# A change to a kernel

A Trainium2 kernel in Tile for eight cores. Each change is traced through the code before it is run; then its result is given, and at the end why.

## The inputs

From the reference program:

~~~python
kernel_name = 'mk_seq_preln_d1_jaxref_r8_61f6dc'
_drawn_inputs = setup_float32
def setup_float32(seed: int=0):
    np.random.seed(seed)
    _w = jnp.asarray
    def _L0_attn_setup():
        import jax, jax.numpy as jnp
        import numpy as np
        N_HEADS = 16
        HEAD_DIM = 64
        ROPE_THETA = 10000.0
        EPS = 1e-06
        def _rmsnorm(x, w):
            rms = jnp.sqrt(jnp.mean(jnp.square(x), axis=-1, keepdims=True) + EPS)
            return x / rms * w
        def _rope(x, cos, sin):
            x1, x2 = jnp.split(x, 2, axis=-1)
            return jnp.concatenate([x1 * cos - x2 * sin, x1 * sin + x2 * cos], axis=-1)
        key = jax.random.key(0)
        ks = jax.random.split(key, 3)
        B, T, C = (2, 256, 128)
        x = jax.random.normal(ks[0], (B, T, C), dtype=jnp.float32)
        wqkv = jax.random.normal(ks[1], (3 * N_HEADS * HEAD_DIM, C), dtype=jnp.float32) * C ** (-0.5)
        wo = jax.random.normal(ks[2], (C, N_HEADS * HEAD_DIM), dtype=jnp.float32) * (N_HEADS * HEAD_DIM) ** (-0.5)
        q_norm_w = jnp.ones((HEAD_DIM,), dtype=jnp.float32)
        k_norm_w = jnp.ones((HEAD_DIM,), dtype=jnp.float32)
        return {'x': x, 'wqkv': wqkv, 'wo': wo, 'q_norm_w': q_norm_w, 'k_norm_w': k_norm_w}
    _L0_attn_in = _L0_attn_setup()
    def _L0_ffn_setup():
        import math
        import jax, jax.numpy as jnp
        import numpy as np
        NUM_EXPERTS = 16
        TOP_K = 2
        CAPACITY_FACTOR = 1.25
        key = jax.random.key(0)
        k1, k2, k3, k4 = jax.random.split(key, 4)
        d, dff, E = (128, 512, NUM_EXPERTS)
        x = jax.random.normal(k1, (4, 256, d), dtype=jnp.float32)
        router_w = jax.random.normal(k2, (E, d), dtype=jnp.float32) * d ** (-0.5)
        router_b = jnp.zeros((E,), dtype=jnp.float32)
        w1 = jax.random.normal(k3, (E, d, dff), dtype=jnp.float32) * 0.02
        b1 = jnp.zeros((E, dff), dtype=jnp.float32)
        w2 = jax.random.normal(k4, (E, dff, d), dtype=jnp.float32) * 0.02
        b2 = jnp.zeros((E, d), dtype=jnp.float32)
        return {'x': x, 'router_w': router_w, 'router_b': router_b, 'w1': w1, 'b1': b1, 'w2': w2, 'b2': b2}
    _L0_ffn_in = _L0_ffn_setup()
    _d = {'L0_attn_x': _L0_attn_in['x'], 'L0_attn_wqkv': _L0_attn_in['wqkv'], 'L0_attn_wo': _L0_attn_in['wo'], 'L0_attn_q_norm_w': _L0_attn_in['q_norm_w'], 'L0_attn_k_norm_w': _L0_attn_in['k_norm_w'], 'L0_ffn_router_w': _L0_ffn_in['router_w'], 'L0_ffn_router_b': _L0_ffn_in['router_b'], 'L0_ffn_w1': _L0_ffn_in['w1'], 'L0_ffn_b1': _L0_ffn_in['b1'], 'L0_ffn_w2': _L0_ffn_in['w2'], 'L0_ffn_b2': _L0_ffn_in['b2']}
    _x0 = _d['L0_attn_x']
    _d['L0_attn_x'] = jax.random.normal(jax.random.fold_in(jax.random.key(0), 1), (8, 512, 128), dtype=_x0.dtype)
    del _x0
    return _d
def setup_float32(seed=0):
    import zlib
    import numpy as np
    out = dict(_drawn_inputs(seed))
    spreads = {'L0_attn_q_norm_w': (1.0, 0.2),
     'L0_attn_k_norm_w': (1.0, 0.2),
     'L0_ffn_router_b': (0.0, 0.294),
     'L0_ffn_b1': (0.0, 0.455),
     'L0_ffn_b2': (0.0, 0.1)}
    factors = {}
    for name, (base, spread) in spreads.items():
        noise = np.random.default_rng([zlib.crc32(name.encode()), seed]).standard_normal(out[name].shape)
        drawn = base * np.exp(spread * noise) if base else spread * noise
        out[name] = jnp.asarray(drawn.astype(out[name].dtype))
    for name, factor in factors.items():
        out[name] = (out[name] * factor).astype(out[name].dtype)
    return out
def setup_inputs():
    return {k: jnp.asarray(v).astype(jnp.bfloat16) for k, v in setup_float32(0).items()}
~~~

## The kernel

This version passes the check below. Parts that the changes do not touch are left out, as marked.

~~~python
import numpy as np
import ml_dtypes
import concourse.bass as bass
import concourse.tile as tile
from concourse import mybir
BF = mybir.dt.bfloat16
F32 = mybir.dt.float32
I32 = mybir.dt.int32
ALU = mybir.AluOpType
ACTF = mybir.ActivationFunctionType
AX = mybir.AxisListType
T, C, H, D, E, F = 512, 128, 16, 64, 16, 512
NT = T // 128
CAP = 640
LIMIT = 60.0
def input_shard_spec():
    return {"L0_attn_x": (("core_a", "core_b", "hbm"), None, None)}
def _consts():
    p = np.arange(128)
    ident = np.eye(128)
    blk = (p[:, None] // 32 == p[None, :] // 32) / 64.0
    tri = (p[None, :] >= p[:, None]).astype(np.float64)
    su = (p[:, None] < p[None, :]).astype(np.float64)
    ones = np.ones((128, 128))
    ind = (p[:, None] // 32 == np.arange(4)[None, :]) / 64.0
    pad = np.zeros((128, 4))
    io = np.broadcast_to(np.repeat(np.where(p < BS, 1.0 + p, -0.5), 4)[None, :], (128, 512))
    inv = 1.0 / 10000.0 ** (np.arange(0, 64, 2, dtype=np.float32) / 64)
    fr = np.arange(T, dtype=np.float32)[None, :] * inv[p % 32][:, None]
    allc = np.concatenate([ident, blk, tri, su, ones, ind, pad, np.cos(fr), np.sin(fr), io], 1)
    return allc.astype(ml_dtypes.bfloat16)
ND = 2
BS = 64
NI = 2
NTH = 512 // BS - 1
NOV = 1024 // (BS + 1)
def _fconsts():
    p = np.arange(128)
    thr = np.where(p[:, None] < ND, 1e9, BS * np.arange(1.0, NTH + 1)[None, :])
    return np.concatenate([thr, np.broadcast_to(np.arange(NOV)[None, :], (128, NOV)), p[:, None]], 1).astype(np.float32)
def kernel(tc: tile.TileContext, ins: dict, outs: list) -> None:
    nc = tc.nc
    x, wqkv, wo = ins["L0_attn_x"], ins["L0_attn_wqkv"], ins["L0_attn_wo"]
# ... lines 44 to 47 left out
    cb_d = nc.inline_tensor(_consts(), name="kconst_bf")
    rm_d = nc.inline_tensor(np.tril(np.ones((8, 8), np.float32), -1), name="kconst_rank")
    fc_d = nc.inline_tensor(_fconsts(), name="kconst_f32")
    from contextlib import ExitStack
    ET = mybir.EngineType
    with ExitStack() as st:
        cp = st.enter_context(tc.sbuf_pool(name="const", bufs=1))
        wks = ExitStack()
        wk = wks.enter_context(tc.sbuf_pool(name="work", bufs=2))
        st.enter_context(tc.manual_schedule(engines={ET.PE, ET.Activation, ET.DVE, ET.Pool}))
        ps = ExitStack()
        ps_s = ps.enter_context(tc.psum_pool(name="ps_s", bufs=2))
        ps_o = ps.enter_context(tc.psum_pool(name="ps_o", bufs=1))
        ps_m = ps.enter_context(tc.psum_pool(name="ps_m", bufs=2))
        V, S, P, X = nc.vector, nc.scalar, nc.gpsimd, nc.tensor
        zt = cp.tile([128, 512], BF, name="zt")
        V.memset(zt[:], 0.0)
        def warm(n):
            pw = ps_m.tile([128, 512], F32, name="m")
            for _ in range(n):
                X.matmul(pw[:], zt[:, 0:128], zt[:], start=True, stop=True)
        warm(8)
        xs = cp.tile([128, NT, C], BF, name="xs")
        nc.sync.dma_start(out=xs[:], in_=x.rearrange("b (p j) c -> p (b j) c", j=NT))
        wrow = cp.tile([4, 32], BF, name="wrow")
        S.dma_start(out=wrow[0:2, :], in_=qw.rearrange("(h i) -> h i", h=2))
        S.dma_start(out=wrow[2:4, :], in_=kw.rearrange("(h i) -> h i", h=2))
        S.preload_act_table_set("natural_log_exp_and_others")
        cb = cp.tile([128, 648], BF, name="cb")
        nc.sync.dma_start(out=cb[:], in_=cb_d[:, 0:648])
        wqk = cp.tile([128, 4, 2, 2, C], BF, name="wqk")
        def load_qk(g):
            for n in range(2):
                for h in range(2):
                    src = wqkv[1024 * n + 256 * g:1024 * n + 256 * g + 256, :].rearrange("(j h i) c -> h j i c", j=4, h=2)[h]
                    nc.sync.dma_start(out=wqk[:, g, n, h, :], in_=src)
        load_qk(0)
        cs = cp.tile([128, 1024], BF, name="cs")
        nc.sync.dma_start(out=cs[:], in_=cb_d[:, 648:648 + 1024])
        wvs = cp.tile([128, 8, C], BF, name="wvs")
        nc.sync.dma_start(out=wvs[:], in_=wqkv[2048:3072, :].rearrange("(n p) c -> p n c", p=128))
        for g in range(1, 4):
            load_qk(g)
        wosb = cp.tile([128, 8, 128], BF, name="wosb")
        nc.sync.dma_start(out=wosb[:], in_=wo.rearrange("c (n e) -> c n e", e=128))
        b1sb = cp.tile([64, 128], BF, name="b1sb")
        nc.sync.dma_start(out=b1sb[:], in_=b1.rearrange("e (k f) -> (e k) f", f=128))
        fc = cp.tile([128, NTH + NOV + 1], F32, name="fc")
        nc.sync.dma_start(out=fc[:], in_=fc_d[:, :])
        io = cp.tile([128, 512], BF, name="io")
        nc.sync.dma_start(out=io[:], in_=cb_d[:, 1672:2184])
        thr, iov, icol = fc[:, 0:NTH], fc[:, NTH:NTH + NOV], fc[:, NTH + NOV:NTH + NOV + 1]
        rwsb = cp.tile([16, C], BF, name="rwsb")
        nc.sync.dma_start(out=rwsb[:], in_=rw[:, :])
        rbs = cp.tile([128, E], BF, name="rbs")
        nc.sync.dma_start(out=rbs[:], in_=rb.rearrange("(o e) -> o e", o=1).broadcast_to([128, E]))
        b2sb = cp.tile([16, 128], BF, name="b2sb")
        nc.sync.dma_start(out=b2sb[:], in_=b2[:, :])
        w1sb = cp.tile([128, E, F], BF, name="w1sb")
        w2sb = cp.tile([128, E, 4, C], BF, name="w2sb")
        for q in range(4):
            nc.sync.dma_start(out=w1sb[:, 4 * q:4 * q + 4], in_=w1.rearrange("e d f -> d e f")[:, 4 * q:4 * q + 4])
            nc.sync.dma_start(out=w2sb[:, 4 * q:4 * q + 4], in_=w2.rearrange("e (k p) d -> p e k d", p=128)[:, 4 * q:4 * q + 4])
        ident, blk, tri, su, ones = (cb[:, 128 * i:128 * i + 128] for i in range(5))
        cos, sin = cs[:, 0:512], cs[:, 512:1024]
        pid = nc.gpsimd.partition_id()
        rmask = cp.tile([128, 8], F32, name="rmask")
        nc.gpsimd.dma_start(out=rmask[:], in_=rm_d[bass.ds(pid, 1), :].broadcast_to([128, 8]))
        va = cp.tile([128, NT, H, 65], BF, name="va")
        P.memset(va[:, :, :, 64:65], 1.0)
        st6 = wk.tile([128, NT, 6], F32, name="l1st")
        mv = wk.tile([128, NT, 2], F32, name="l1mv")
        rs = wk.tile([128, NT], F32, name="l1rs")
# ... lines 121 to 124 left out
        S.activation(out=rs[:], in_=mv[:, :, 1], func=ACTF.Ln, bias=1e-5)
        S.activation(out=rs[:], in_=rs[:], func=ACTF.Exp, scale=-0.5)
        wexp = cp.tile([4, 4, 32], BF, name="wexp")
        V.tensor_copy(wexp[:], wrow[:].unsqueeze(1).broadcast_to([4, 4, 32]))
        wf = cp.tile([128, 4], F32, name="wf")
        pr = ps_m.tile([128, 4], F32, name="m")
        X.matmul(pr[:], wexp[:].rearrange("k j i -> k (j i)"), ident[0:4, 0:4], start=True, stop=True)
        xn = cp.tile([128, NT, C], BF, name="xn")
        for t in range(NT):
            (V if t < 3 else P).tensor_scalar(out=xn[:, t, :], in0=xs[:, t, :], scalar1=mv[:, t, 0:1], scalar2=rs[:, t:t + 1], op0=ALU.subtract, op1=ALU.mult)
        S.copy(wf[:], pr[:])
        tab = cp.tile([128, 4, 2, 512], BF, name="tab")
        def table(eng, i):
            tr, hf = ((cos, 0), (sin, 1), (sin, 0), (cos, 1))[i]
            for n in range(2):
                eng.tensor_scalar(out=tab[:, i, n, :], in0=tr, scalar1=wf[:, 2 * n + hf:2 * n + hf + 1], scalar2=0.125 if n == 0 else 1.0, op0=ALU.mult, op1=ALU.mult)
        wqT = cp.tile([128, 4, 2, 2, 128], BF, name="wqT")
        def trans_qk(g, evac):
            pw = ps_m.tile([128, 512], BF, name="m")
            for n in range(4):
                X.transpose(pw[:, 128 * n:128 * n + 128], wqk[:, g, n // 2, n % 2, :], ident)
            evac(wqT[:, g].rearrange("c n h m -> c (n h m)"), pw[:])
        xT = cp.tile([128, T], BF, name="xT")
        pt = ps_m.tile([128, 512], BF, name="m")
# ... lines 149 to 156 left out
        wvT = cp.tile([128, 1024], BF, name="wvT")
        def trans_v(b, evac):
            pw = ps_m.tile([128, 512], BF, name="m")
            for n in range(4):
                X.transpose(pw[:, 128 * n:128 * n + 128], wvs[:, 4 * b + n, :], ident)
            evac(wvT[:, 512 * b:512 * b + 512], pw[:])
        def v_proj(t, b, evac):
            pv = ps_m.tile([128, 512], F32, name="m")
            X.matmul(pv[:], xT[:, 128 * t:128 * t + 128], wvT[:, 512 * b:512 * b + 512], start=True, stop=True)
            evac(va[:, t, 8 * b:8 * b + 8, 0:64], pv[:].rearrange("p (h d) -> p h d", d=64))
        woT = cp.tile([128, 8, 128], BF, name="woT")
        rwT = cp.tile([128, 16], BF, name="rwT")
        b1T = cp.tile([128, 64], F32, name="b1T")
        def trans_wo(b, evac):
            pw = ps_m.tile([128, 512], BF, name="m")
            for n in range(4):
                X.transpose(pw[:, 128 * n:128 * n + 128], wosb[:, 4 * b + n, :], ident)
            evac(woT[:, 4 * b:4 * b + 4].rearrange("c n e -> c (n e)"), pw[:])
        def trans_small():
            pr = ps_m.tile([128, 16], BF, name="m")
            X.transpose(pr[:], rwsb[:], ident[0:16, 0:16])
            V.tensor_copy(rwT[:], pr[:])
            pr = ps_m.tile([128, 64], BF, name="m")
            X.transpose(pr[:], b1sb[:], ident[0:64, 0:64])
            V.tensor_copy(b1T[:], pr[:])
        oT = cp.tile([128, 8, T], BF, name="oT")
        RAa = cp.tile([128, 4, 2, 512], BF, name="RAa")
        RBa = cp.tile([128, 4, 2, 512], BF, name="RBa")
        offs = [0, 512, 896, 1152]
        G = [dict() for _ in range(4)]
        def proj(g, hf, evq, evk):
            d = G[g]
            qkx = d["qk%d" % hf] = wk.tile([128, 2, 512], BF, name="qk%d" % hf)
            for n, ev in enumerate((evq, evk)):
                pq = ps_m.tile([128, 512], F32, name="m")
                X.matmul(pq[:], wqT[:, g, n, hf, :], xT[:], start=True, stop=True)
                ev(qkx[:, n, :], pq[:])
        def square(g, hf):
            d = G[g]
            sq = d["sq%d" % hf] = wk.tile([128, 2, 512], BF, name="sq%d" % hf)
            V.tensor_mul(sq[:], d["qk%d" % hf][:], d["qk%d" % hf][:])
        def rope(g):
            d = G[g]
            A, B = d["qk0"], d["qk1"]
            d["t"] = ta, tb, td, te = [wk.tile([128, 2, 512], BF, name=nm) for nm in ("ta", "tb", "td", "te")]
            P.tensor_mul(tb[:], B[:], tab[:, 1])
            V.tensor_mul(ta[:], A[:], tab[:, 0])
            V.tensor_mul(td[:], A[:], tab[:, 2])
            V.tensor_mul(te[:], B[:], tab[:, 3])
        def ssq(g, n):
            d = G[g]
            d["p%d" % n] = pss = ps_m.tile([128, 512], F32, name="m")
            for hf in range(2):
                X.matmul(pss[:], blk, d["sq%d" % hf][:, n, :], start=hf == 0, stop=hf == 1)
        def ln(g, n):
            d = G[g]
            if n == 0:
                d["ln"] = wk.tile([128, 2, 512], F32, name="ln")
            S.activation(out=d["ln"][:, n, :], in_=d["p%d" % n][:], func=ACTF.Ln, bias=1e-6)
        def rstd(g):
            d = G[g]
            d["rr"] = wk.tile([128, 2, 512], BF, name="rr")
            S.activation(out=d["rr"][:], in_=d["ln"][:], func=ACTF.Exp, scale=-0.5)
        def fin_a(g):
            d = G[g]
            ta, tb, td, te = d["t"]
            V.tensor_add(td[:], td[:], te[:])
        def fin_b(g, eng):
            ta, tb, td, te = G[g]["t"]
            eng.tensor_sub(ta[:], ta[:], tb[:])
        def fin_c(g):
            d = G[g]
            ta, tb, td, te = d["t"]
            V.tensor_mul(RBa[:, g], td[:], d["rr"][:])
            V.tensor_mul(RAa[:, g], ta[:], d["rr"][:])
        def scores(g, j):
            d = G[g]
            if j == 0:
                d["pT"] = wk.tile([128, 4, 1280], BF, name="pT")
            pT = d["pT"]
            w = T - 128 * j
            sp = [ps_s.tile([128, 2, 512], F32, name="s") for _ in range(2)]
# ... lines 239 to 244 left out
        def sel(g, j):
            v = G[g]["pT"][:, :, offs[j]:offs[j] + 128]
            P.affine_select(out=v, in_=v, pattern=[[0, 4], [1, 128]], compare_op=ALU.is_ge, fill=0.0, base=0, channel_multiplier=-1)
        def pv(g, i):
            d = G[g]
            if i == 0:
                d["ob"] = wk.tile([128, 4, 4, 64], BF, name="ob")
            if i % 2 == 0:
                d["po"] = ps_o.tile([128, 2, 512], F32, name="o")
            pov = d["po"][:, :, 0:260].rearrange("p u (h d) -> p u h d", d=65)
            for h in range(4):
                for j in range(i + 1):
                    o = offs[j] + 128 * (i - j)
                    X.matmul(pov[:, i % 2, h, :], d["pT"][:, h, o:o + 128], va[:, j, 4 * g + h, :], start=j == 0, stop=j == i)
        def norm(g, ip):
            d = G[g]
            pov = d["po"][:, :, 0:260].rearrange("p u (h d) -> p u h d", d=65)
            rd = wk.tile([128, 2, 4], F32, name="rd")
            V.reciprocal(rd[:], pov[:, :, :, 64])
            V.tensor_mul(d["ob"][:, 2 * ip:2 * ip + 2], pov[:, :, :, 0:64], rd[:].unsqueeze(3).broadcast_to([128, 2, 4, 64]))
        def pvt(g, ip, last=False):
            d = G[g]
            pt = ps_m.tile([128, 2, 256], BF, name="m")
            for i in range(2):
                for n in range(2):
                    X.transpose(pt[:, n, 128 * i:128 * i + 128], d["ob"][:, 2 * ip + i, 2 * n:2 * n + 2, :].rearrange("p h d -> p (h d)"), ident)
            V.tensor_copy(oT[:, 2 * g:2 * g + 2, 256 * ip:256 * ip + 256], pt[:])
        vc, sc = V.tensor_copy, S.copy
        def proj2(g, hf, pool, nm, evac):
            d = G[g]
            qkx = d["qk%d" % hf] = wk.tile([128, 2, 512], BF, name="qk%d" % hf)
            pq = pool.tile([128, 2, 512], F32, name=nm)
            for n in range(2):
                X.matmul(pq[:, n, :], wqT[:, g, n, hf, :], xT[:], start=True, stop=True)
            evac(qkx[:], pq[:])
        def v_pair(t, b, evac):
            pv = ps_o.tile([128, 2, 512], F32, name="o")
            for u in range(2):
                X.matmul(pv[:, u, :], xT[:, 128 * (t + u):128 * (t + u) + 128], wvT[:, 512 * b:512 * b + 512], start=True, stop=True)
            evac(va[:, t:t + 2, 8 * b:8 * b + 8, 0:64], pv[:].rearrange("p t (h d) -> p t h d", d=64))
# ... lines 285 to 289 left out
        d["sq1"] = wk.tile([128, 2, 512], BF, name="sq1")
        S.activation(out=d["sq1"][:], in_=d["qk1"][:], func=ACTF.Square)
# ... lines 292 to 307 left out
        warm(6)
        def wo_part(lo, hi, px, stop=False):
            for t in range(NT):
                for n in range(lo, hi):
                    X.matmul(px[:, t, :], oT[:, n, t:T:NT], woT[:, n, :], start=n == 0 and t == 0, stop=stop and t == NT - 1 and n == hi - 1)
        am = cp.tile([4, 1], BF, name="am")
        V.tensor_reduce(out=am[:], in_=wrow[:], op=ALU.max, axis=AX.X, apply_absolute_value=True)
        pam = ps_m.tile([1, 4], F32, name="m")
        X.matmul(pam[:], am[:], ident[0:4, 0:4], start=True, stop=True)
        amx = cp.tile([1, 4], F32, name="amx")
        V.tensor_copy(amx[:], pam[:])
        bq = cp.tile([1, 2], F32, name="bq")
        V.reduce_max(out=bq[:], in_=amx[:].rearrange("o (n h) -> o n h", n=2), axis=AX.X)
        bd2 = cp.tile([1, 1], F32, name="bd2")
        V.tensor_mul(bd2[:], bq[:, 0:1], bq[:, 1:2])
        flag = cp.tile([1, 1], I32, name="flag")
        V.tensor_scalar(out=flag[:], in0=bd2[:], scalar1=LIMIT / 8.0, scalar2=None, op0=ALU.is_gt)
        px = None
        for g in range(4):
# ... lines 327 to 376 left out
            if g == 3:
# ... lines 378 to 381 left out
                px = ps_m.tile([128, NT, C], F32, name="m")
# ... lines 383 to 401 left out
        x2 = cp.tile([128, NT, C], F32, name="x2")
        st6 = wk.tile([128, NT, 6], F32, name="l2st")
        mv = wk.tile([128, NT, 2], F32, name="l2mv")
        rs = wk.tile([128, NT], F32, name="l2rs")
# ... lines 406 to 408 left out
        with tc.If(unsafe > 0, preferred_fallthrough_block=False):
            fM = fk.tile([128, 896], F32, name="fM")
            P.memset(fM[:], 0.0)
            P.affine_select(out=fM[:], in_=fM[:], pattern=[[-1, 896]], compare_op=ALU.is_ge, fill=-1e30, base=384, channel_multiplier=1)
            with tc.For_i(0, 4, 1) as gi:
                Rg = fk.tile([128, 2, 2, 512], BF, name="fR")
                V.tensor_copy(Rg[:, 0], RAa[:, bass.ds(gi, 1)].rearrange("p g n t -> p (g n) t"))
                V.tensor_copy(Rg[:, 1], RBa[:, bass.ds(gi, 1)].rearrange("p g n t -> p (g n) t"))
                vg = fk.tile([128, NT, 4, 65], BF, name="fv")
                for j in range(NT):
                    V.tensor_copy(vg[:, j], va[:, j, bass.ds(gi * 4, 4), :])
                fob = fk.tile([128, 4, 4, 64], BF, name="ob")
                with tc.For_i(0, 4, 1) as qi:
                    Rq = fk.tile([128, 2, 128], BF, name="fq")
                    V.tensor_copy(Rq[:], Rg[:, :, 0, bass.ds(qi * 128, 128)])
                    for h in range(4):
                        b = 32 * h
                        sp = ps_s.tile([128, 2, 512], F32, name="s")
                        for hf in range(2):
                            X.matmul(sp[:, 0, :], Rq[b:b + 32, hf, :], Rg[b:b + 32, hf, 1, :], start=hf == 0, stop=hf == 1, tile_position=(b, 0))
                        sb = fk.tile([128, 512], F32, name="fs")
                        V.tensor_add(sb[:], sp[:, 0, :], fM[:, bass.ds(384 - qi * 128, 512)])
                        nm = fk.tile([128, 1], F32, name="fm")
                        V.reduce_max(out=nm[:], in_=sb[:], axis=AX.X)
                        V.tensor_scalar(out=nm[:], in0=nm[:], scalar1=-1.0, scalar2=None, op0=ALU.mult)
                        pb_ = fk.tile([128, 512], BF, name="fp")
                        S.activation(out=pb_[:], in_=sb[:], func=ACTF.Exp, bias=nm[:])
                        ptp = ps_o.tile([128, 512], BF, name="o")
                        for j in range(NT):
                            X.transpose(ptp[:, 128 * j:128 * j + 128], pb_[:, 128 * j:128 * j + 128], ident)
                        pts = fk.tile([128, 512], BF, name="ft")
                        V.tensor_copy(pts[:], ptp[:])
                        po = ps_s.tile([128, 2, 512], F32, name="s")
                        for j in range(NT):
                            X.matmul(po[:, 0, 0:65], pts[:, 128 * j:128 * j + 128], vg[:, j, h, :], start=j == 0, stop=j == NT - 1)
                        rd = fk.tile([128, 1], F32, name="frd")
                        V.reciprocal(rd[:], po[:, 0, 64:65])
                        V.tensor_scalar(out=fob[:, bass.ds(qi, 1), h].rearrange("p q d -> p (q d)"), in0=po[:, 0, 0:64], scalar1=rd[:], scalar2=None, op0=ALU.mult)
                for ip in range(2):
                    pt = ps_o.tile([128, 2, 256], BF, name="o")
# ... lines 449 to 459 left out
        S.activation(out=rs[:], in_=mv[:, :, 1], func=ACTF.Ln, bias=1e-5)
        S.activation(out=rs[:], in_=rs[:], func=ACTF.Exp, scale=-0.5)
        S.preload_act_table_set("gelu_and_others")
        warm(7)
        xc = cp.tile([128, NT, C], F32, name="xc")
        xh = cp.tile([128, NT, C], BF, name="xh")
        xl = cp.tile([128, NT, C], BF, name="xl")
# ... lines 467 to 472 left out
        x2T = cp.tile([128, T], BF, name="x2T")
        pt = ps_m.tile([128, 512], BF, name="m")
# ... lines 475 to 479 left out
        mp = st.enter_context(tc.sbuf_pool(name="moe", bufs=1))
        hp = st.enter_context(tc.sbuf_pool(name="hp", bufs=2))
        ps_h = st.enter_context(tc.psum_pool(name="ps_h", bufs=3))
        ps_y = st.enter_context(tc.psum_pool(name="ps_y", bufs=2))
        ps_r = st.enter_context(tc.psum_pool(name="ps_r", bufs=2))
        ps_c = st.enter_context(tc.psum_pool(name="ps_c", bufs=1))
        vc, sc = V.tensor_copy, S.copy
        HT, PY, YD = {}, {}, {}
        def up(e, k):
            if k == 0:
                HT[e] = hp.tile([128, 4, T], BF, name="hT")
            ph = ps_h.tile([128, 512], F32, name="h")
            X.matmul(ph[:], w1sb[:, e, 128 * k:128 * k + 128], x2T[:], start=True, stop=True)
            S.activation(out=HT[e][:, k, :], in_=ph[:], func=ACTF.Gelu, bias=b1T[:, 4 * e + k:4 * e + k + 1])
        def down(e, t):
            if t == 0:
                PY[e] = ps_y.tile([128, NT, C], F32, name="y")
            for k in range(4):
                X.matmul(PY[e][:, t, :], HT[e][:, k, 128 * t:128 * t + 128], w2sb[:, e, k, :], start=k == 0, stop=k == 3)
        def dense_out(e, evac):
            YD[e] = mp.tile([128, NT, C], F32, name="yD%d" % e)
            evac(YD[e][:], PY[e][:])
        acc = mp.tile([128, NT, C], F32, name="acc")
        gt = mp.tile([128, NT, E], F32, name="gt")
        def accum(e):
            P.tensor_mul(YD[e][:], YD[e][:], gt[:, :, e:e + 1].broadcast_to([128, NT, C]))
            P.tensor_add(acc[:], YD[e][:], (acc if e else x2)[:])
        NM = E - ND
        NBLK = NM + NI
        SP = mp.tile([128, NBLK, 128, NT], BF, name="SP")
        GT = mp.tile([128, NBLK, T], BF, name="GT")
        xg = mp.tile([128, NBLK, 128], BF, name="xg")
        gs = mp.tile([128, NBLK], F32, name="gs")
        YB = mp.tile([128, NBLK, C], BF, name="YB")
        slot = mp.tile([128, E, NT], BF, name="slot")
        slo = mp.tile([128, NI, NT], BF, name="slo")
        gco = mp.tile([128, NI, NT], BF, name="gco")
        bco = mp.tile([128, NI, 4], F32, name="bco")
        gtb = mp.tile([128, NT, E], BF, name="gtb")
        HB, EV = {}, {}
        iot = io[:].rearrange("p (s t) -> p s t", t=NT)
        def sbuild(i, eng):
            s_ = slot[:, ND + i, :] if i < NM else slo[:, i - NM, :]
            eng.tensor_tensor(out=SP[:, i], in0=iot, in1=s_.unsqueeze(1).broadcast_to([128, 128, NT]), op=ALU.is_equal)
        def gather(i, evac):
            pg = ps_r.tile([128, 128], F32, name="r")
            for t in range(NT):
                X.matmul(pg[:], xh[:, t, :], SP[:, i, :, t], start=t == 0, stop=t == NT - 1)
            evac(xg[:, i], pg[:])
        def sup(i):
            e = ND + i
            ph = ps_h.tile([128, 4, 128], F32, name="h")
            HB[i] = hp.tile([128, 4, 128], BF, name="hB")
            for k in range(4):
                w = w1sb[:, e, 128 * k:128 * k + 128] if i < NM else w1sb[:, bass.ds(EV[i - NM], 1), 128 * k:128 * k + 128].rearrange("p e f -> p (e f)")
                X.matmul(ph[:, k, :], w, xg[:, i, :], start=True, stop=True)
            for k in range(4):
                b_ = b1T[:, 4 * e + k:4 * e + k + 1] if i < NM else bco[:, i - NM, k:k + 1]
                S.activation(out=HB[i][:, k, :], in_=ph[:, k, :], func=ACTF.Gelu, bias=b_)
        def sdown(i, evac):
            py = ps_y.tile([128, C], F32, name="y")
            for k in range(4):
                w = w2sb[:, ND + i, k, :] if i < NM else w2sb[:, bass.ds(EV[i - NM], 1), k, :].rearrange("p e c -> p (e c)")
                X.matmul(py[:], HB[i][:, k, :], w, start=k == 0, stop=k == 3)
            evac(YB[:, i], py[:])
        def slot_gates(lo, hi):
            pg = ps_r.tile([128, NBLK], F32, name="r")
            for i in range(lo, hi):
                for t in range(NT):
                    g_ = gtb[:, t, ND + i:ND + i + 1] if i < NM else gco[:, i - NM, t:t + 1]
                    X.matmul(pg[:, i:i + 1], SP[:, i, :, t], g_, start=t == 0, stop=t == NT - 1)
            V.tensor_copy(gs[:, lo:hi], pg[:, lo:hi])
        def tr(i, act):
            pt = ps_r.tile([128, T], BF, name="r")
            for t in range(NT):
                X.transpose(pt[:, 128 * t:128 * t + 128], SP[:, i, :, t], ident)
            if act:
                S.activation(out=GT[:, i], in_=pt[:], func=ACTF.Copy, scale=gs[:, i:i + 1])
            else:
                V.tensor_scalar(out=GT[:, i], in0=pt[:], scalar1=gs[:, i:i + 1], scalar2=None, op0=ALU.mult)
        pcm = ps_c.tile([128, NT, C], F32, name="c")
        def comb(i):
            for t in range(NT):
                X.matmul(pcm[:, t, :], GT[:, i, 128 * t:128 * t + 128], YB[:, i], start=False, stop=i == NBLK - 1 and t == NT - 1)
        for k in range(3):
            up(0, k)
        pl = ps_r.tile([128, NT, E], F32, name="r")
        for t in range(NT):
            X.matmul(pl[:, t, :], x2T[:, 128 * t:128 * t + 128], rwT[:], start=t == 0, stop=False)
        xlT = mp.tile([128, T], BF, name="xlT")
        pt = ps_r.tile([128, 512], BF, name="r")
        for t in range(NT):
            X.transpose(pt[:, 128 * t:128 * t + 128], xl[:, t, :], ident)
        V.tensor_copy(xlT[:], pt[:])
        up(0, 3)
        for t in range(NT):
            X.matmul(pl[:, t, :], xlT[:, 128 * t:128 * t + 128], rwT[:], start=False, stop=t == NT - 1)
        lg = mp.tile([128, NT, E], F32, name="lg")
        V.tensor_add(lg[:], pl[:], rbs[:].unsqueeze(1).broadcast_to([128, NT, E]))
        m8 = mp.tile([128, NT, 8], F32, name="m8")
        for t in range(NT):
            V.max(out=m8[:, t, :], in_=lg[:, t, :])
        mask = mp.tile([128, NT, E], BF, name="mask")
        V.tensor_tensor(out=mask[:], in0=lg[:], in1=m8[:, :, 1:2].broadcast_to([128, NT, E]), op=ALU.is_ge)
        tot = mp.tile([128, E], BF, name="tot")
        with nc.allow_low_precision("counts up to 4"):
            V.reduce_sum(out=tot[:], in_=mask[:].rearrange("p t e -> p e t"), axis=AX.X)
        up(1, 0)
        up(1, 1)
        pc = ps_r.tile([128, 2, E], F32, name="r")
        X.matmul(pc[:, 0, :], su, tot[:], start=True, stop=True)
        X.matmul(pc[:, 1, :], ones, tot[:], start=True, stop=True)
        pre = mp.tile([128, NT, E], BF, name="pre")
        P.memset(pre[:, 0, :], 0.0)
        P.tensor_copy(pre[:, 1, :], mask[:, 0, :])
        V.tensor_add(pre[:, 2, :], mask[:, 0, :], mask[:, 1, :])
        V.tensor_sub(pre[:, 3, :], tot[:], mask[:, 3, :])
        pos = mp.tile([128, NT, E], F32, name="pos")
        V.tensor_tensor(out=pos[:], in0=pre[:], in1=pc[:, 0:1, :].broadcast_to([128, NT, E]), op=ALU.add)
        V.scalar_tensor_tensor(out=slot[:].rearrange("p e t -> p t e"), in0=pos[:], scalar=1.0, in1=mask[:], op0=ALU.add, op1=ALU.mult)
        sbuild(0, V)
        cnt = mp.tile([128, E], F32, name="cnt")
        V.tensor_copy(cnt[:], pc[:, 1, :])
        lsh = mp.tile([128, NT, E], F32, name="lsh")
        ms = mp.tile([128, NT], F32, name="ms")
        V.tensor_add(ms[:], m8[:, :, 0], m8[:, :, 1])
        V.scalar_tensor_tensor(out=lsh[:], in0=ms[:].unsqueeze(2).broadcast_to([128, NT, E]), scalar=-0.5, in1=lg[:], op0=ALU.mult, op1=ALU.add)
        call = mp.tile([128, 8, E], F32, name="call")
        with tc.collective(replica_groups=[list(range(8))], shared_outs=[call[:]], sems=1) as cc:
            (recv,) = cc.sems
            inc = cc.remote_dma_broadcast_einops(call[:], cnt[:], remote_sem=recv, repeat="R p f -> S p R f")
            cc.wait_inc(recv, inc, acquire=[call[:]])
        down(0, 0)
        up(1, 2)
        down(0, 1)
        down(0, 2)
        up(1, 3)
        down(0, 3)
        th = mp.tile([128, NT, E], F32, name="th")
        S.activation(out=th[:], in_=lsh[:], func=ACTF.Tanh)
        pm = mp.tile([128, NT, E], F32, name="pm")
        den = mp.tile([128, NT], F32, name="den")
        def gates_a():
            V.scalar_tensor_tensor(out=pm[:], in0=th[:], scalar=1.0, in1=mask[:], op0=ALU.add, op1=ALU.mult)
            V.reduce_sum(out=den[:], in_=pm[:], axis=AX.X)
        def gates_b():
            cm = mp.tile([128, 8, E], F32, name="cm")
            V.tensor_mul(cm[:], call[:], rmask[:].unsqueeze(2).broadcast_to([128, 8, E]))
            off = mp.tile([128, E], F32, name="off")
            V.reduce_sum(out=off[:], in_=cm[:].rearrange("p r e -> p e r"), axis=AX.X)
            gpos = mp.tile([128, NT, E], F32, name="gpos")
            V.tensor_add(gpos[:], pos[:], off[:].unsqueeze(1).broadcast_to([128, NT, E]))
            V.scalar_tensor_tensor(out=gt[:], in0=gpos[:], scalar=float(CAP), in1=pm[:], op0=ALU.is_lt, op1=ALU.mult)
            ks = mp.tile([128, NT], F32, name="ks")
            V.reduce_sum(out=ks[:], in_=gt[:], axis=AX.X)
            V.scalar_tensor_tensor(out=ks[:], in0=den[:], scalar=1e-9, in1=ks[:], op0=ALU.mult, op1=ALU.add)
            V.reciprocal(ks[:], ks[:])
            V.tensor_mul(gt[:], gt[:], ks[:].unsqueeze(2).broadcast_to([128, NT, E]))
            V.tensor_copy(gtb[:], gt[:])
        def bias2():
            gT = mp.tile([16, T], BF, name="gT")
            pg = ps_r.tile([16, T], BF, name="r")
            for t in range(NT):
                X.transpose(pg[:, 128 * t:128 * t + 128], gtb[:, t, :], ident)
            V.tensor_copy(gT[:], pg[:])
            for t in range(NT):
                X.matmul(pcm[:, t, :], gT[:, 128 * t:128 * t + 128], b2sb[:], start=t == 0, stop=False)
        eid = mp.tile([1, NOV + 1], I32, name="eid")
        base = mp.tile([128, NOV], F32, name="base")
        nov = mp.tile([16, 1], BF, name="nov")
        os_ = mp.tile([16, 2], F32, name="os_")
        selT = mp.tile([16, NOV], BF, name="selT")
        def further_a():
            po1 = ps_r.tile([16, 1], F32, name="r")
            X.matmul(po1[:], tot[:], ones[:, 0:1], start=True, stop=True)
            n3 = mp.tile([16, NTH], F32, name="n3")
            V.tensor_tensor(out=n3[:], in0=po1[:].broadcast_to([16, NTH]), in1=thr[0:16], op=ALU.is_gt)
            with nc.allow_low_precision("small counts"):
                V.reduce_sum(out=nov[:], in_=n3[:], axis=AX.X)
        def further_b():
            po2 = ps_r.tile([16, 2], F32, name="r")
            X.matmul(po2[:, 0:1], su[0:16, 0:16], nov[:], start=True, stop=True)
            X.matmul(po2[:, 1:2], su[0:16, 0:16], nov[:], start=True, stop=False)
            X.matmul(po2[:, 1:2], ident[0:16, 0:16], nov[:], start=False, stop=True)
            V.tensor_copy(os_[:], po2[:])
            ge = mp.tile([16, NOV], F32, name="ge")
            V.tensor_scalar(out=ge[:], in0=iov[0:16], scalar1=os_[:, 0:1], scalar2=None, op0=ALU.is_ge)
            V.scalar_tensor_tensor(out=selT[:], in0=iov[0:16], scalar=os_[:, 1:2], in1=ge[:], op0=ALU.is_lt, op1=ALU.mult)
        def further_c():
            ef = mp.tile([16, 2], BF, name="ef")
            V.tensor_copy(ef[:, 0:1], icol[0:16])
            V.tensor_scalar(out=ef[:, 1:2], in0=os_[:, 0:1], scalar1=-1.0, scalar2=-63.0, op0=ALU.mult, op1=ALU.add)
            fb = mp.tile([16, 128], BF, name="fb")
            V.tensor_copy(fb[:], ef[:, 1:2].broadcast_to([16, 128]))
            po3 = ps_r.tile([128, 2, NOV + 1], F32, name="r")
            X.matmul(po3[0:1, 0, 0:NOV], ef[:, 0:1], selT[:], start=True, stop=True)
            X.matmul(po3[0:1, 0, NOV:NOV + 1], ones[0:16, 0:1], nov[:], start=True, stop=True)
            X.matmul(po3[:, 1, 0:NOV], fb[:], selT[:], start=True, stop=True)
            V.tensor_copy(eid[:], po3[0:1, 0, :])
            V.tensor_tensor(out=base[:], in0=po3[:, 1, 0:NOV], in1=iov, op=ALU.add)
            V.tensor_scalar(out=base[:], in0=base[:], scalar1=64.0, scalar2=float(BS), op0=ALU.add, op1=ALU.mult)
        def pick(sl, gc, bc, bs, ev):
            mk = hp.tile([128, NT], F32, name="mk")
            V.scalar_tensor_tensor(out=mk[:], in0=pos[:, :, bass.ds(ev, 1)].rearrange("p t e -> p (t e)"), scalar=1.0, in1=mask[:, :, bass.ds(ev, 1)].rearrange("p t e -> p (t e)"), op0=ALU.add, op1=ALU.mult)
            V.tensor_scalar(out=sl, in0=mk[:], scalar1=bs, scalar2=None, op0=ALU.subtract)
            V.tensor_copy(gc, gt[:, :, bass.ds(ev, 1)].rearrange("p t e -> p (t e)"))
            V.tensor_copy(bc, b1T[:, bass.ds(ev * 4, 4)])
        def further_d():
            for b in range(NI):
                EV[b] = nc.values_load(eid[:, b:b + 1], engines=(ET.PE, ET.DVE), min_val=0, max_val=E - 1)
                pick(slo[:, b], gco[:, b], bco[:, b], base[:, b:b + 1], EV[b])
        DS, TC_ = {}, {}
        sbuild(1, V)
        gather(0, vc)
        gates_a()
        down(1, 0)
        down(1, 1)
        sup(0)
        gather(1, vc)
        down(1, 2)
        down(1, 3)
        dense_out(0, sc)
        sbuild(2, V)
        sbuild(3, V)
        dense_out(1, vc)
        sup(1)
        gather(2, vc)
        sdown(0, vc)
        sbuild(4, V)
        sbuild(5, V)
        sup(2)
        gather(3, vc)
        sdown(1, vc)
        gates_b()
        accum(0)
        sup(3)
        gather(4, vc)
        sdown(2, vc)
        bias2()
        slot_gates(0, 4)
        further_a()
        sbuild(6, V)
        sbuild(7, V)
        nt = 0
        for i in range(4, NBLK + 1):
            if i < NBLK:
                sup(i)
            if i == 4:
                further_b()
            if i == 5:
                further_c()
            if i == 6:
                further_d()
                accum(1)
            if i + 4 < NBLK:
                sbuild(i + 4, V)
            if i + 1 < NBLK:
                gather(i + 1, vc)
            if i in (5, 8, 11):
                slot_gates(i - 1, i + 2)
            if i == 14:
                slot_gates(i - 1, NBLK)
            sdown(i - 1, vc)
            for _ in range(2 if i % 3 == 0 else 1):
                if nt < i - 1:
                    tr(nt, nt % 2)
                    if nt:
                        comb(nt - 1)
                    nt += 1
        while nt < NBLK:
            tr(nt, nt % 2)
            comb(nt - 1)
            nt += 1
        nov_r = nc.values_load(eid[:, NOV:NOV + 1], engines=(ET.PE, ET.Activation, ET.DVE, ET.Pool, ET.SP), min_val=0, max_val=NOV)
        comb(NBLK - 1)
        ob_ = mp.tile([128, NT, C], BF, name="ob_")
        with tc.If(nov_r > NI, preferred_fallthrough_block=False):
            with tc.For_i(NI, nov_r, 1) as b:
                ev = nc.values_load(eid[:, bass.ds(b, 1)], engines=(ET.PE, ET.DVE), min_val=0, max_val=E - 1)
                sl = mp.tile([128, NT], BF, name="sl")
                gc = mp.tile([128, NT], BF, name="gc")
                bc = mp.tile([128, 4], F32, name="bc")
                bs = mp.tile([128, 1], F32, name="bs")
                V.tensor_copy(bs[:], base[:, bass.ds(b, 1)])
                pick(sl[:], gc[:], bc[:], bs[:], ev)
                So = mp.tile([128, 128, NT], BF, name="So")
                V.tensor_tensor(out=So[:], in0=iot, in1=sl[:].unsqueeze(1).broadcast_to([128, 128, NT]), op=ALU.is_equal)
                pg = ps_r.tile([128, 132], F32, name="r")
                for t in range(NT):
# ... lines 769 to 771 left out
                xo = mp.tile([128, 129], F32, name="xo")
                V.tensor_copy(xo[:], pg[:, 0:129])
                xob = mp.tile([128, 128], BF, name="xob")
                V.tensor_copy(xob[:], xo[:, 0:128])
                pt = ps_r.tile([128, T], BF, name="r")
                for t in range(NT):
                    X.transpose(pt[:, 128 * t:128 * t + 128], So[:, :, t], ident)
                GTo = mp.tile([128, T], BF, name="GTo")
                S.copy(GTo[:], pt[:])
                ph = ps_h.tile([128, 4, 128], F32, name="h")
                for k in range(4):
                    X.matmul(ph[:, k, :], w1sb[:, bass.ds(ev, 1), 128 * k:128 * k + 128].rearrange("p e f -> p (e f)"), xob[:], start=True, stop=True)
                Ho = mp.tile([128, 4, 128], BF, name="Ho")
                for k in range(4):
                    S.activation(out=Ho[:, k, :], in_=ph[:, k, :], func=ACTF.Gelu, bias=bc[:, k:k + 1])
                py = ps_y.tile([128, C], F32, name="y")
                for k in range(4):
                    X.matmul(py[:], Ho[:, k, :], w2sb[:, bass.ds(ev, 1), k, :].rearrange("p e c -> p (e c)"), start=k == 0, stop=k == 3)
                Yo = mp.tile([128, C], BF, name="Yo")
                V.tensor_scalar(out=Yo[:], in0=py[:], scalar1=xo[:, 128:129], scalar2=None, op0=ALU.mult)
                pa = ps_h.tile([128, NT, C], F32, name="h")
                for t in range(NT):
# ... lines 794 to 796 left out
        every = mp.tile([128, 8, NT * C], BF, name="every")
        with tc.collective(replica_groups=[list(range(8))], shared_outs=[every[:]], sems=1) as cc:
            (recv,) = cc.sems
            inc = cc.remote_dma_broadcast_einops(every[:], ob_[:].rearrange("p t c -> p (t c)"), remote_sem=recv, repeat="R p f -> S p R f")
            cc.wait_inc(recv, inc, acquire=[every[:]])
        ov = out.rearrange("b (p j) c -> p b (j c)", j=NT)
        for r in range(2):
            nc.sync.dma_start(out=ov[:, 4 * r:4 * r + 4], in_=every[:, 4 * r:4 * r + 4])
~~~

## The check

Each version is built for the chip and then run in the instruction-level simulator with its race detector on. The run must end, and the outputs must be finite and agree with the reference within bounds. A version can fail by a data race, a semaphore race, a deadlock, NaN or inf, wrong values, a read of memory that it has not written, or a refusal by the build. The simulator fills memory that was never written with NaN and refuses most reads of bytes that still belong to an earlier tile. Tile gives a tile its slot at its first write; tiles of one tag take their slots in the order in which the code first writes them, while other ready work may be reordered; a deadlock over slots is found when the kernel is built.

## Change 1, to the kernel above

~~~diff
--- before.py
+++ after.py
@@ -37,7 +37,7 @@
 def _fconsts():
     p = np.arange(128)
     thr = np.where(p[:, None] < ND, 1e9, BS * np.arange(1.0, NTH + 1)[None, :])
-    return np.concatenate([thr, np.broadcast_to(np.arange(NOV)[None, :], (128, NOV)), p[:, None]], 1).astype(np.float32)
+    return np.concatenate([thr, np.broadcast_to(np.arange(NOV)[None, :], (128, NOV)), p[:, None], np.where(p < BS, 1.0 + p, -0.5)[:, None]], 1).astype(np.float32)
 def kernel(tc: tile.TileContext, ins: dict, outs: list) -> None:
     nc = tc.nc
     x, wqkv, wo = ins["L0_attn_x"], ins["L0_attn_wqkv"], ins["L0_attn_wo"]
@@ -92,11 +92,11 @@
         nc.sync.dma_start(out=wosb[:], in_=wo.rearrange("c (n e) -> c n e", e=128))
         b1sb = cp.tile([64, 128], BF, name="b1sb")
         nc.sync.dma_start(out=b1sb[:], in_=b1.rearrange("e (k f) -> (e k) f", f=128))
-        fc = cp.tile([128, NTH + NOV + 1], F32, name="fc")
+        fc = cp.tile([128, NTH + NOV + 2], F32, name="fc")
         nc.sync.dma_start(out=fc[:], in_=fc_d[:, :])
         io = cp.tile([128, 512], BF, name="io")
         nc.sync.dma_start(out=io[:], in_=cb_d[:, 1672:2184])
-        thr, iov, icol = fc[:, 0:NTH], fc[:, NTH:NTH + NOV], fc[:, NTH + NOV:NTH + NOV + 1]
+        thr, iov, icol, ipl = fc[:, 0:NTH], fc[:, NTH:NTH + NOV], fc[:, NTH + NOV:NTH + NOV + 1], fc[:, NTH + NOV + 1:NTH + NOV + 2]
         rwsb = cp.tile([16, C], BF, name="rwsb")
         nc.sync.dma_start(out=rwsb[:], in_=rw[:, :])
         rbs = cp.tile([128, E], BF, name="rbs")
@@ -529,7 +529,7 @@
         def sup(i):
             e = ND + i
             ph = ps_h.tile([128, 4, 128], F32, name="h")
-            HB[i] = hp.tile([128, 4, 128], BF, name="hB")
+            HB[i] = hp.tile([128, 4, 128], BF, name="hB", bufs=5)
             for k in range(4):
                 w = w1sb[:, e, 128 * k:128 * k + 128] if i < NM else w1sb[:, bass.ds(EV[i - NM], 1), 128 * k:128 * k + 128].rearrange("p e f -> p (e f)")
                 X.matmul(ph[:, k, :], w, xg[:, i, :], start=True, stop=True)
@@ -549,6 +549,8 @@
                     g_ = gtb[:, t, ND + i:ND + i + 1] if i < NM else gco[:, i - NM, t:t + 1]
                     X.matmul(pg[:, i:i + 1], SP[:, i, :, t], g_, start=t == 0, stop=t == NT - 1)
             V.tensor_copy(gs[:, lo:hi], pg[:, lo:hi])
+        def spread(i):
+            V.tensor_scalar(out=GT[:, i], in0=BC[:, i], scalar1=ipl, scalar2=gs[:, i:i + 1], op0=ALU.is_equal, op1=ALU.mult)
         def tr(i, act):
             pt = ps_r.tile([128, T], BF, name="r")
             for t in range(NT):
@@ -557,6 +559,7 @@
                 S.activation(out=GT[:, i], in_=pt[:], func=ACTF.Copy, scale=gs[:, i:i + 1])
             else:
                 V.tensor_scalar(out=GT[:, i], in0=pt[:], scalar1=gs[:, i:i + 1], scalar2=None, op0=ALU.mult)
+        CH = ((0, 3), (3, 6), (6, 10), (10, NM))
         pcm = ps_c.tile([128, NT, C], F32, name="c")
         def comb(i):
             for t in range(NT):
@@ -589,6 +592,9 @@
         pc = ps_r.tile([128, 2, E], F32, name="r")
         X.matmul(pc[:, 0, :], su, tot[:], start=True, stop=True)
         X.matmul(pc[:, 1, :], ones, tot[:], start=True, stop=True)
+        cnt = mp.tile([128, E], F32, name="cnt")
+        V.tensor_copy(cnt[:], pc[:, 1, :])
+        call = mp.tile([128, 8, E], F32, name="call")
         pre = mp.tile([128, NT, E], BF, name="pre")
         P.memset(pre[:, 0, :], 0.0)
         P.tensor_copy(pre[:, 1, :], mask[:, 0, :])
@@ -597,45 +603,59 @@
         pos = mp.tile([128, NT, E], F32, name="pos")
         V.tensor_tensor(out=pos[:], in0=pre[:], in1=pc[:, 0:1, :].broadcast_to([128, NT, E]), op=ALU.add)
         V.scalar_tensor_tensor(out=slot[:].rearrange("p e t -> p t e"), in0=pos[:], scalar=1.0, in1=mask[:], op0=ALU.add, op1=ALU.mult)
+        with tc.collective(replica_groups=[list(range(8))], shared_outs=[call[:]], sems=1) as cc:
+            (recv,) = cc.sems
+            inc = cc.remote_dma_broadcast_einops(call[:], cnt[:], remote_sem=recv, repeat="R p f -> S p R f")
+            cc.wait_inc(recv, inc, acquire=[call[:]])
         sbuild(0, V)
-        cnt = mp.tile([128, E], F32, name="cnt")
-        V.tensor_copy(cnt[:], pc[:, 1, :])
+        down(0, 0)
+        up(1, 2)
+        slT = mp.tile([16, T], BF, name="slT")
+        sld = tc.dram_tile([E, T], BF, name="sld")
+        BC = mp.tile([128, NM, T], BF, name="BC")
+        pt = ps_r.tile([16, T], BF, name="r")
+        for t in range(NT):
+            X.transpose(pt[:, 128 * t:128 * t + 128], slot[:, :, t], ident)
+        V.tensor_copy(slT[:], pt[:])
+        nc.sync.dma_start(out=sld[:, :], in_=slT[:])
+        for lo, hi in CH:
+            nc.sync.dma_start(out=BC[:, lo:hi], in_=sld[ND + lo:ND + hi, :].unsqueeze(0).broadcast_to([128, hi - lo, T]))
+        sbuild(1, V)
+        down(0, 1)
+        up(1, 3)
+        gather(0, vc)
+        down(0, 2)
+        down(0, 3)
         lsh = mp.tile([128, NT, E], F32, name="lsh")
         ms = mp.tile([128, NT], F32, name="ms")
         V.tensor_add(ms[:], m8[:, :, 0], m8[:, :, 1])
         V.scalar_tensor_tensor(out=lsh[:], in0=ms[:].unsqueeze(2).broadcast_to([128, NT, E]), scalar=-0.5, in1=lg[:], op0=ALU.mult, op1=ALU.add)
-        call = mp.tile([128, 8, E], F32, name="call")
-        with tc.collective(replica_groups=[list(range(8))], shared_outs=[call[:]], sems=1) as cc:
-            (recv,) = cc.sems
-            inc = cc.remote_dma_broadcast_einops(call[:], cnt[:], remote_sem=recv, repeat="R p f -> S p R f")
-            cc.wait_inc(recv, inc, acquire=[call[:]])
-        down(0, 0)
-        up(1, 2)
-        down(0, 1)
-        down(0, 2)
-        up(1, 3)
-        down(0, 3)
         th = mp.tile([128, NT, E], F32, name="th")
+        sup(0)
         S.activation(out=th[:], in_=lsh[:], func=ACTF.Tanh)
         pm = mp.tile([128, NT, E], F32, name="pm")
         den = mp.tile([128, NT], F32, name="den")
         def gates_a():
             V.scalar_tensor_tensor(out=pm[:], in0=th[:], scalar=1.0, in1=mask[:], op0=ALU.add, op1=ALU.mult)
             V.reduce_sum(out=den[:], in_=pm[:], axis=AX.X)
-        def gates_b():
-            cm = mp.tile([128, 8, E], F32, name="cm")
-            V.tensor_mul(cm[:], call[:], rmask[:].unsqueeze(2).broadcast_to([128, 8, E]))
-            off = mp.tile([128, E], F32, name="off")
-            V.reduce_sum(out=off[:], in_=cm[:].rearrange("p r e -> p e r"), axis=AX.X)
-            gpos = mp.tile([128, NT, E], F32, name="gpos")
-            V.tensor_add(gpos[:], pos[:], off[:].unsqueeze(1).broadcast_to([128, NT, E]))
-            V.scalar_tensor_tensor(out=gt[:], in0=gpos[:], scalar=float(CAP), in1=pm[:], op0=ALU.is_lt, op1=ALU.mult)
-            ks = mp.tile([128, NT], F32, name="ks")
-            V.reduce_sum(out=ks[:], in_=gt[:], axis=AX.X)
-            V.scalar_tensor_tensor(out=ks[:], in0=den[:], scalar=1e-9, in1=ks[:], op0=ALU.mult, op1=ALU.add)
-            V.reciprocal(ks[:], ks[:])
-            V.tensor_mul(gt[:], gt[:], ks[:].unsqueeze(2).broadcast_to([128, NT, E]))
-            V.tensor_copy(gtb[:], gt[:])
+        cm = mp.tile([128, 8, E], F32, name="cm")
+        off = mp.tile([128, E], F32, name="off")
+        gpos = mp.tile([128, NT, E], F32, name="gpos")
+        gk = mp.tile([128, NT, E], F32, name="gk")
+        ks = mp.tile([128, NT], F32, name="ks")
+        kr = mp.tile([128, NT], F32, name="kr")
+        krb = kr[:].unsqueeze(2).broadcast_to([128, NT, E])
+        gates_b = [
+            lambda: V.tensor_mul(cm[:], call[:], rmask[:].unsqueeze(2).broadcast_to([128, 8, E])),
+            lambda: V.reduce_sum(out=off[:], in_=cm[:].rearrange("p r e -> p e r"), axis=AX.X),
+            lambda: V.tensor_add(gpos[:], pos[:], off[:].unsqueeze(1).broadcast_to([128, NT, E])),
+            lambda: V.scalar_tensor_tensor(out=gk[:], in0=gpos[:], scalar=float(CAP), in1=pm[:], op0=ALU.is_lt, op1=ALU.mult),
+            lambda: V.reduce_sum(out=ks[:], in_=gk[:], axis=AX.X),
+            lambda: V.scalar_tensor_tensor(out=ks[:], in0=den[:], scalar=1e-9, in1=ks[:], op0=ALU.mult, op1=ALU.add),
+            lambda: V.reciprocal(kr[:], ks[:]),
+            lambda: V.tensor_mul(gtb[:], gk[:], krb),
+            lambda: P.tensor_mul(gt[:], gk[:], krb),
+        ]
         def bias2():
             gT = mp.tile([16, T], BF, name="gT")
             pg = ps_r.tile([16, T], BF, name="r")
@@ -688,66 +708,80 @@
             for b in range(NI):
                 EV[b] = nc.values_load(eid[:, b:b + 1], engines=(ET.PE, ET.DVE), min_val=0, max_val=E - 1)
                 pick(slo[:, b], gco[:, b], bco[:, b], base[:, b:b + 1], EV[b])
-        DS, TC_ = {}, {}
-        sbuild(1, V)
-        gather(0, vc)
-        gates_a()
+        g = iter(gates_b)
+        chain = lambda: next(g)()
+        sbuild(2, V)
+        gather(1, vc)
         down(1, 0)
         down(1, 1)
-        sup(0)
-        gather(1, vc)
+        gates_a()
+        sup(1)
+        dense_out(0, sc)
+        sbuild(3, V)
+        gather(2, vc)
         down(1, 2)
         down(1, 3)
-        dense_out(0, sc)
-        sbuild(2, V)
-        sbuild(3, V)
+        sup(2)
         dense_out(1, vc)
-        sup(1)
-        gather(2, vc)
         sdown(0, vc)
+        gather(3, vc)
+        chain()
         sbuild(4, V)
+        chain()
+        sup(3)
+        sdown(1, vc)
+        chain()
+        gather(4, vc)
+        chain()
         sbuild(5, V)
-        sup(2)
-        gather(3, vc)
-        sdown(1, vc)
-        gates_b()
+        chain()
+        sup(4)
+        sdown(2, vc)
+        chain()
+        gather(5, vc)
+        chain()
+        chain()
+        chain()
         accum(0)
-        sup(3)
-        gather(4, vc)
-        sdown(2, vc)
-        bias2()
-        slot_gates(0, 4)
-        further_a()
-        sbuild(6, V)
-        sbuild(7, V)
+        accum(1)
         nt = 0
-        for i in range(4, NBLK + 1):
+        for i in range(5, NBLK + 1):
             if i < NBLK:
                 sup(i)
-            if i == 4:
-                further_b()
-            if i == 5:
-                further_c()
-            if i == 6:
-                further_d()
-                accum(1)
-            if i + 4 < NBLK:
-                sbuild(i + 4, V)
+            if i + 1 < NBLK:
+                sbuild(i + 1, V)
+            sdown(i - 2, vc) if i == 5 else None
+            sdown(i - 1, vc)
             if i + 1 < NBLK:
                 gather(i + 1, vc)
-            if i in (5, 8, 11):
-                slot_gates(i - 1, i + 2)
-            if i == 14:
-                slot_gates(i - 1, NBLK)
-            sdown(i - 1, vc)
-            for _ in range(2 if i % 3 == 0 else 1):
-                if nt < i - 1:
-                    tr(nt, nt % 2)
+            if i == 5:
+                slot_gates(0, 4)
+                bias2()
+                further_a()
+            if i == 6:
+                slot_gates(4, 8)
+                further_b()
+            if i == 7:
+                further_c()
+            if i == 8:
+                further_d()
+            if i == 10:
+                slot_gates(8, 12)
+            if i == 12:
+                slot_gates(12, NM)
+            if i == NBLK - 1:
+                slot_gates(NM, NBLK)
+                for u in range(NM, NBLK):
+                    tr(u, u % 2)
+            for _ in range(2 if i % 3 else 1):
+                if nt < min(i - 1, NM):
+                    spread(nt)
                     if nt:
                         comb(nt - 1)
                     nt += 1
         while nt < NBLK:
-            tr(nt, nt % 2)
+            if nt < NM:
+                spread(nt)
             comb(nt - 1)
             nt += 1
         nov_r = nc.values_load(eid[:, NOV:NOV + 1], engines=(ET.PE, ET.Activation, ET.DVE, ET.Pool, ET.SP), min_val=0, max_val=NOV)
~~~

### Trace

1. Hunks in order.
 - `_fconsts`: one more column, `1+p` for p<64, else -0.5.
 - `fc`: 24 columns (7+15+2); new view `ipl`.
 - `hB`: five slots in place of two.
 - `spread(i)`: reads `BC`, `ipl`, `gs`; writes `GT[:, i]`.
 - `CH`: four chunks of 0..13.
 - `cnt`, `call` and the collective move up; new `slT`, DRAM `sld`, `BC`; a `ps_r` transpose tile; four broadcast DMAs.
 - `lsh`, Tanh, `sup(0)` change order.
 - `gates_b` becomes nine lambdas; new `gk`, `kr`.
 - Main schedule: builds, gathers, downs, gates, `further_*`, `tr`, `comb` re-timed.

2. Is `ipl` in range and right? The concatenation gives 7+15+1+1 = 24 columns, and `fc` is [128, 24]. `ipl` is column 23. `io` holds the same values, `np.where(p < BS, 1.0 + p, -0.5)`, along the slot axis, so partition s of `ipl` equals `iot` at slot s.

3. Does `spread` give what `tr` gave? `tr` wrote `GT[s, 128t+p]` = (slot[p,e,t] == iot_s) times gs[s]. Now `X.transpose(pt[:, 128*t:...], slot[:, :, t], ident)` puts slot[p,e,t] at `slT[e, 128t+p]`, and row e is broadcast to all partitions. Chunk (0,3) reads sld rows 2..4 into BC 0..2; chunk (10,14) reads rows 12..15 into BC 10..13. Thus `BC[:, i]` is expert ND+i, as in `sbuild`. An unrouted token has slot 0, which matches neither 1..64 nor -0.5. Slots are bf16 with exact integers to 256, and only 1..64 matter. The product is rounded to bf16 once, as in `tr`. Values agree.

4. Operand legality. `spread` takes a bf16 SBUF input and two [128,1] fp32 pointer scalars; the Trainium skill requires two pointer scalars to share a dtype, and both `fc` and `gs` are F32. The transpose of bf16 into a BF PSUM tile [16,512] has 128-column unit-step runs, even and word-aligned, so each element lands at its own address. `P.tensor_mul(gt, gk, krb)` touches SBUF only.

5. DRAM round trip: can a `BC` load read `sld` before it is written? The order of two DMAs on one queue is no order of completion; the skill wants a semaphore wait. `sld` is a `tc.dram_tile`, so the write `sld[:, :]` and reads `sld[ND+lo:...]` are accesses of one tile, and Tile draws read-after-write edges from access history with the semaphores. The same tracking orders `spread` behind the `BC` loads and the DMA behind `V.tensor_copy(slT...)`.

6. Collective moved up. Who writes `cnt`? `V.tensor_copy(cnt[:], pc[:, 1, :])`, now right after the count matmuls. `call` is read only by the first lambda, after `acquire=[call[:]]`. It keeps its own semaphore and shared output. Pool instructions placed just ahead are `P.memset(pre...)` and `P.tensor_copy(pre...)`, and all cores send before they need any data from peers.

7. `ps_r` slots (two). Order: `pl`, xlT `pt`, `pc`, slT `pt`, gather 0. `pc` needs xlT's `pt` freed by xlT's copy, earlier on V. slT's `pt` needs `pl` freed by the `lg` add, earlier. Gather 0 needs `pc` freed by `cnt` and `pos`, both earlier on V than its evacuation. Later users (gathers, `slot_gates`, `bias2`, `further_*`, `tr`) evacuate directly after writing. No wait points forward.

8. `ps_y` slots (two): PY[0], PY[1], then `sdown(0)`. It needs PY[0] freed by `dense_out(0, sc)`, on ACT after sup(1)'s Gelu, whose matmuls precede `sdown(0)` on PE. `sdown(1)` needs `dense_out(1, vc)`, on V before sdown 0's copy. `ps_h`: each `ph` is freed by its own Gelu. Closed.

9. ACT order around Tanh: `sup(0)` Gelu, then Tanh on `lsh`. `sup(0)` waits for `xg[0]`; V writes it and then `lsh`, with no need of Tanh. `gates_a` on V follows gather 1's copy, and PE's gather 1 needs only `sbuild(1)`. No cycle.

10. `hB`: before the loop sups 0..4 and sdowns 0..2; at i=5 `sup(5)` makes the sixth tile, reusing HB[0], whose reader `sdown(0)` is earlier on PE. At i=5 sdowns 3 and 4 run, at i=6 sdown 5, at i=16 sdown 15. Every index 0..15 is covered once.

11. `chain` calls: one, one, one, one, one, one, then three: nine, equal to the list, so no StopIteration and no step lost. `pm` and `den` come from `gates_a` before the fourth and sixth entries. `gtb` and `gt` are written before `accum(0)`, `bias2` and `slot_gates`.

12. Loop, `SP` and `gs`. `sbuild` 0..5 precede it; trip i builds i+1. i=5: `slot_gates(0,4)`, spreads 0,1, comb 0. i=6: build 7, `slot_gates(4,8)` reads SP 4..7, spread 2. i=7: 3,4. i=8: 5,6. i=9: 7. i=10: build 11, gates 8..11, spread 8. i=11: 9. i=12: build 13, gates 12,13, spread 10. i=13: 11; i=14: 12; i=15: 13. Each `gs` column precedes its spread. Combs trail by one; at i=5 comb 0 follows `bias2`, whose `start=t == 0` opens the `pcm` bank, and YB[k] is always written first (comb 12 at i=15, sdown 12 at i=13).

13. Further blocks: a, b, c, d at i=5,6,7,8. `sbuild(14)` at i=13 and `sup(14)` at i=14 use `slo`, `EV`, `bco` from i=8. At i=15 `slot_gates(14,16)` reads SP 14, 15, the latter built at i=14, then `tr(14)`, `tr(15)`. The tail gives comb 13, comb 14, and `comb(NBLK - 1)` with the stop. All sixteen once.

14. Space. Growth is BC 14*512*2 = 14336, hB 3*1024 = 3072, slT 1024, small tiles about 0.3 KiB: about 18.3 KiB. Printed tiles: const about 107,600 bytes, moe about 82,700, hp about 13,400, near 203,700 of about 208 KiB. The line that closes the work pool and the one that opens `fk` are left out, so the exact total cannot be formed; the two-slot work pool open beside these would have overfilled the earlier version, so it must be closed by then.

15. Weighing. No fault was met in order, slots, indices or values. The riskiest new access is the `BC` load from `sld`; it is closed by the tracked tile `sld = tc.dram_tile([E, T], BF, name="sld")`, written by the DMA from `slT` before the loop over `CH`. Left over are the unseen pool lines behind the space total. A pass is forecast.

Verdict before the run: it passes the check (chance of passing: 84 in 100).

### Result

The version passed the check.

## Why change 1 passed

A near version read memory that it had not written, or went out of bounds:

~~~text
concourse.bass_interp.WorkerFailure: Worker process crashed during simulation: 1 (exit code 1), 2 (exit code 1), 3 (exit code 1), 4 (exit code 1), 5 (exit code 1), 6 (exit code 1), 7 (exit code 1), 8 (exit code 1)
Worker 1 raised RuntimeError: Attempt to read data for sbuf tensor SP_1241 (id: 136) accessed memory that's potentially conflicting with
- sq1_429 (line 196, id: 69)
(The other workers' errors are in this exception's `raised`, and on stderr.)
~~~

From that version to this one:

~~~diff
--- before.py
+++ after.py
@@ -766,5 +766,5 @@
             if i == 8:
                 further_d()
-            if i == 9:
+            if i == 10:
                 slot_gates(8, 12)
             if i == 12:
~~~

The tightest place is the moment at which `slot_gates(lo, hi)` reads `SP[:, i, :, t]`, since this change moved both the builds and the gate calls. `sbuild(0)` to `sbuild(5)` stand before the loop, and trip i issues `sbuild(i + 1, V)` ahead of its gate call. `slot_gates(8, 12)` needs SP 8 to 11, and block 11 is built at trip 10, so `if i == 10:` is the earliest trip that works. The other calls hold too: `slot_gates(4, 8)` at trip 6 follows the build of 7, `slot_gates(12, NM)` at trip 12 follows the build of 13, and `slot_gates(NM, NBLK)` at trip 15 follows the build of 15 at trip 14.

The near version differs only in `if i == 9:`. There the last build issued is block 10, so the matmuls for block 11 are issued before any write of `SP[:, 11]`. A write issued later gives the read nothing to depend on. The message names `SP_1241` against `sq1_429`, a tile of the earlier work pool whose bytes SP reuses; the message prints no slice, but the one line that differs moves only this call, and of its blocks 8 to 11 only block 11 is unwritten at trip 9. The deciding rule comes from the code's issue order and from the checker's refusal of bytes that still belong to an earlier tile.

On a chip. No chip run of this version is shown, and a pass in the simulator leaves that open.

The trace in hindsight. Step 12 decided it, with "i=10: build 11, gates 8..11", the exact pair that the near version breaks. One false step: step 9 says "PE's gather 1 needs only `sbuild(1)`"; it also reads `xh` and needs the `ps_r` slot freed by the copy into `slT`, the fourth of the six tiles from `pl` to gather 1. That copy is issued earlier on V, so no cycle follows. Step 14 rested on left-out lines for the closing of the work pool; the pass settles that the space suffices, and the near message shows SP on bytes that had been `sq1`'s. Step 5 rested on the tracking of `tc.dram_tile`, which the pass bears out in the simulator only.

To carry over. When a change moves builds of slices and a call that reads a range of them inside one loop, work out for the highest index in each range the trip that writes it, and check that this write is issued before the read.
